# A change to a kernel

A Trainium2 kernel in raw Bass. Each change is traced through the code before it is run; then its result is given, and at the end why.

## The inputs

From the reference program:

~~~python
kernel_name = 'mk_metaformer_d1_conv_nchw1024_r2_adc235'
~~~

The reference program's inputs, by name, type and shape:

~~~text
x: float32 [4, 512, 24, 24]
L0_conv_global_token: float32 [1, 1, 128]
L0_conv_in_proj_w: float32 [512, 128]
L0_conv_conv_w: float32 [256, 4]
L0_conv_conv_b: float32 [256]
L0_conv_x_proj_w: float32 [40, 256]
L0_conv_dt_proj_w: float32 [256, 8]
L0_conv_dt_proj_b: float32 [256]
L0_conv_A_log: float32 [256, 16]
L0_conv_D: float32 [256]
L0_conv_out_proj_w: float32 [128, 256]
L0_ffn_memory_tokens: float32 [256, 128, 512]
L0_ffn_memory_router: float32 [512, 256]
~~~

## The kernel

This version passes the check below. Parts that the changes do not touch are left out, as marked.

~~~python
from contextlib import ExitStack
import concourse.bass as bass
from concourse import mybir
from concourse.bass import ds
F32 = mybir.dt.float32
BF16 = mybir.dt.bfloat16
U32 = mybir.dt.uint32
ACT = mybir.ActivationFunctionType
ALU = mybir.AluOpType
P = 128
BATCH, DIM, HH, WW = 4, 512, 24, 24
Q = DIM // P
HALVES = 2
NS = 16
RANK = 8
TAPS = 4
HIST = TAPS - 1
ROWS = 4
CHUNKS = HH // ROWS
TOK = ROWS * WW
T = TOK * Q
UNITS = CHUNKS * BATCH
SLOT = HIST + T
TOPK = 8
MEM, MT = 256, 128
BC = 2 * NS
PARTS = 3
DTROW = PARTS * BC
XROWS = DTROW + RANK
XP_M = XROWS
NEG_LIMIT = -44.0
EXP_LIMIT = 1.0e19
EPS_C, EPS_T = 1e-6, 1e-5
LOG_C, LOG_D, LOG_G, LOG_H = 0.34222454, 1.83313539, 0.33814541, 1.75319741 ** 2
# ... lines 35 to 45 stand in the diff
    return POOL_STATES.index(n)
def build(nc, x, tok, w_in, conv_w, conv_b, xp_w, dt_w, dt_b, a_log, dvec, op_w, mem, router, out):
    ctx = ExitStack()
    with ctx:
        def sb(name, shape, dt=F32):
            return ctx.enter_context(nc.sbuf_tensor(name, shape, dt))
# ... lines 52 to 65 stand in the diff
        XC = sb("XC", [P, Q, TOK]); SQ = sb("SQ", [P, Q, TOK])
        LNV = sb("LNV", [P, TOK]); RSTD = sb("RSTD", [P, TOK])
        XC2 = sb("XC2", [P, Q, TOK]); SQ2 = sb("SQ2", [P, Q, TOK])
        LNV2 = sb("LNV2", [P, TOK]); RSTD2 = sb("RSTD2", [P, TOK])
        GATES = sb("GATES", [P, 4 * HALVES * T])
        SG, SE, SR, SS = (GATES[:, i * HALVES * T:(i + 1) * HALVES * T].rearrange("p (h t) -> p h t", h=HALVES)
# ... lines 72 to 75 left out
        PT = sb("PT", [DTROW, 2, T], BF16)
        PART = sb("PART", [DTROW, T], BF16)
        LESS = sb("LESS", [DTROW, PARTS - 1, DTROW], BF16)
        XDT0 = sb("XDT0", [P, 1])
        XDT = sb("XDT", [P, T])
        WT = sb("WT", [P, HALVES, TAPS, P])
        WZT = sb("WZT", [P, HALVES, P])
        XPT = sb("XPT", [P, HALVES, XP_M])
        DTW = sb("DTW", [P, HALVES, P])
# ... lines 85 to 92 stand in the diff
        LOGB = sb("LOGB", [P, 2])
        WNAT = SCAN[:, 0:512].rearrange("p (k c) -> p k c", k=4)
# ... lines 95 to 100 left out
        TL = SCAN[:, 2312:2314]; TR = SCAN[:, 2576:2578]; TS = SCAN[:, 2578:2580]; TDT = SCAN[:, 2314:2316]; TDU = SCAN[:, 2316:2318]
        UB = SCAN[:, 2320:2576].rearrange("p (k c) -> p k c", k=2)
# ... lines 103 to 109 stand in the diff
        x0s = small[:, 16:32].rearrange("p (q b) -> p q b", q=Q)
        r0 = small[:, 32:36]
        WBC = small[:, 40:72]
# ... lines 113 to 119 left out
        SCO = XC[0:BATCH, :, :].rearrange("p q t -> p (q t)")[:, 0:MEM]
        IDX = sb("IDX", [BATCH, TOPK], U32)
# ... lines 122 to 128 stand in the diff
        w_loaded = sem("w_loaded"); wc_loaded = sem("wc_loaded"); x_loaded = sem("x_loaded")
        x_first = [sem(f"x_first{b}") for b in range(BATCH)]
        ffn_loaded = sem("ffn_loaded")
        const_ready = sem("const_ready")
        zeroed = sem("zeroed"); ident_ready = sem("ident_ready"); sel_ready = sem("sel_ready")
        less_set = sem("less_set")
        set_pe = sem("set_pe"); set_act = sem("set_act"); set_dve = sem("set_dve")
        mean_ready = sem("mean_ready"); xc_ready = sem("xc_ready"); sq_ready = sem("sq_ready")
        var_ready = sem("var_ready"); ln_done = sem("ln_done"); rstd_ready = sem("rstd_ready")
        xn_part = sem("xn_part"); xn_ready = sem("xn_ready")
        conv_ready = sem("conv_ready"); clamped = sem("clamped"); sg_chain = sem("sg_chain")
        sg_ready = sem("sg_ready"); u_ready = sem("u_ready"); xp_ready = sem("xp_ready")
        hi_ready = sem("hi_ready"); res_ready = sem("res_ready"); res2_ready = sem("res2_ready"); mid_ready = sem("mid_ready")
        parts_ready = sem("parts_ready"); dtp_ready = sem("dtp_ready"); sp_chain = sem("sp_chain")
# ... lines 143 to 149 stand in the diff
        sgz_ready = sem("sgz_ready"); gz_ready = sem("gz_ready"); v_ready = sem("v_ready")
        op_ready = sem("op_ready"); x2_ready = sem("x2_ready")
        mean2_ready = sem("mean2_ready"); xc2_ready = sem("xc2_ready"); sq2_ready = sem("sq2_ready")
        var2_ready = sem("var2_ready"); ln2_done = sem("ln2_done"); rstd2_ready = sem("rstd2_ready")
        xh2_done = sem("xh2_done"); out_ready = sem("out_ready"); stored = sem("stored")
# ... lines 155 to 161 stand in the diff
        WEIGH = {(COMB, 0): 0, (COMB, 2): 1, (COMB, 7): 2, (COMB, 14): 3}
        MIX = {(COMB, 1): 0, (COMB, 4): 1, (COMB, 12): 2, (COMB + 1, 0): 3}
# ... lines 164 to 172 left out
        def by_row_parity(ap_qt, r1):
            return ap_qt[:, 2 * r1:2 * r1 + 2, :].rearrange("p r (h w) -> p h w r", w=WW)
        def seq_rows(ap_t, r1):
            return ap_t.rearrange("p (h r w s) -> p h r w s", h=ROWS, r=2, w=WW)[:, :, r1]
        def over_q(ap):
            return ap.unsqueeze(1).broadcast_to([P, Q, TOK])
        def over_halves(ap):
            return ap.unsqueeze(1).broadcast_to([P, HALVES, T])
        def at(J, unit):
            return isinstance(J, int) and J == unit
        def positive(eng, s, v):
            if isinstance(v, int) and v <= 0:
                return
            assert isinstance(v, int) or v.min_val > 0
            eng.wait_ge(s, v)
        def run_units(eng, step, before_conv=None, before_front=None, first_main=None):
            def unit(J, par, main=True, front=True, back=True, conv=True, norm=True):
# ... lines 190 to 212 left out
        def _(sp):
# ... lines 214 to 216 left out
            sp.dma_start(CW[:, :, :], conv_w.rearrange("(k e) t -> e k t", e=P)).then_inc(wc_loaded, 16)
            sp.dma_start(WNAT, w_in.rearrange("(k e) c -> e k c", e=P)).then_inc(wc_loaded, 16)
            sp.dma_start(Xc[:, 0, 0], xv[0, :, 0]).then_inc(x_first[0], 16)
            sp.dma_start(OPNAT, op_w).then_inc(w_loaded, 16)
# ... lines 221 to 227 stand in the diff
                         dt_w.rearrange("(k e) r -> e k r", e=P)).then_inc(w_loaded, 16)
            sp.dma_start(DTNAT[:, :, XROWS:XROWS + 1],
                         dt_b.rearrange("(k e r) -> e k r", e=P, r=1), allow_slow_non_contiguous=True).then_inc(w_loaded, 16)
            for b in range(1, BATCH):
                sp.dma_start(Xc[:, 0, b], xv[0, :, b]).then_inc(x_first[b], 16)
            for c in range(1, CHUNKS):
                for b in range(BATCH):
                    sp.dma_start(Xc[:, c, b], xv[c, :, b]).then_inc(x_loaded, 16)
            def write_rows(f, p):
                sp.wait_ge(hi_ready, f + 1)
# ... lines 238 to 250 stand in the diff
                             unit_seq(k).rearrange("p (q t) -> p q t", q=Q)).then_inc(stored, 16)
            def spread(J, par, front=True):
                load_c(J, par, 1)
                if front:
                    write_rows(J + 1, 1 - par)
# ... lines 256 to 261 stand in the diff
                for k in range(TOPK):
                    m = sp.value_load(IDX[b:b + 1, k:k + 1], min_val=0, max_val=MEM - 1)
                    sp.dma_start(G[b % 2][:, k], mem[ds(m, 1)].rearrange("a t d -> (a t) d"))\
                        .then_inc(g_loaded[b], 16)
            def store_routed(b):
                sp.wait_ge(comb_done, b + 1)
                for c in range(2):
                    sp.dma_start(ov[c, b], unit_seq(c * BATCH + b).rearrange("p (q t) -> p q t", q=Q))\
                        .then_inc(stored, 16)
# ... lines 271 to 276 stand in the diff
                    spread(c * BATCH + b + 1, 1 - b % 2)
                    store(c, b, c * BATCH + b)
            sp.dma_start(RW, router.rearrange("(p q) m -> p q m", q=Q)).then_inc(ffn_loaded, 16)
# ... lines 280 to 282 left out
            sp.wait_ge(idx_ready, 1)
            sp.wait_ge(stored, 16 * (UNITS - 3))
            gather(0)
            store(CHUNKS - 1, 1, UNITS - 3)
# ... lines 287 to 295 stand in the diff
            store_routed(1)
            store(CHUNKS - 1, 2, UNITS - 2)
# ... lines 298 to 300 left out
            sp.wait_ge(stored, 16 * (UNITS + 2 * BATCH))
        @block.gpsimd
        def _(pool):
            pool.memset(DTNAT, 0.0).then_inc(zeroed, 1)
            pool.memset(MEANW[:, :], 1.0 / DIM).then_inc(const_ready, 1)
            pool.memset(IDENT[:, :], 0.0).then_inc(zeroed, 1)
# ... lines 307 to 311 left out
            pool.affine_select(out=IDENT[:, :], in_=IDENT[:, :], compare_op=ALU.not_equal, fill=1.0,
                               base=0, pattern=[[-1, P]], channel_multiplier=1).then_inc(ident_ready, 1)
            pool.memset(XDT0[:, :], 1.0).then_inc(const_ready, 1)
            pool.memset(XDT[:, :], 1.0).then_inc(const_ready, 1)
            pool.memset(ONE4[:, :], 1.0).then_inc(const_ready, 1)
            for b in range(BATCH):
                pool.memset(XN[:, b * SLOT:b * SLOT + HIST - 1], 0.0).then_inc(const_ready, 1)
            pool.wait_ge(w_loaded, 16 * N_WLOADS)
# ... lines 320 to 330 stand in the diff
                fp = kp = 1 - par
                if back and s == 1:
                    pool.wait_ge(sgz_ready, k + 1)
                    pool.tensor_tensor(GZ[:, :, :], GZ[:, :, :], SGZ[:, :, :], ALU.mult).then_inc(gz_ready, 1)
                if main and (s > 0 or prev) or (s == 0 and prev):
                    n1 = (s - 1) % NS
# ... lines 337 to 362 stand in the diff
                        .then_inc(xh2_done, 1)
                if back and s == 14:
# ... lines 365 to 381 stand in the diff
            act.preload_act_table_set("natural_log_exp_and_others")
            act.wait_ge(const_ready, 7)
            def weights():
                act.wait_ge(w_loaded, 16 * N_WLOADS)
                act.activation(A[:, :, :], AE[:, :, :], ACT.Exp).then_inc(set_act, 1)
                act.activation(NCB[:, :], CB_[:, :], ACT.Copy, scale=-1.0)
                act.wait_ge(set_act, 1)
                act.activation(A[:, :, :], A[:, :, :], ACT.Copy, scale=-1.0).then_inc(set_act, 1)
# ... lines 390 to 395 left out
                for h in range(HALVES):
# ... lines 397 to 399 left out
                    act.activation(XPT[:, h, DTROW:XROWS], xp[:, 0:RANK], ACT.Copy)
                    last = act.activation(DTW[DTROW:XROWS + 1, h], PP[DTROW:XROWS + 1, 1, 128 + h * P:256 + h * P],
                                          ACT.Copy)
# ... lines 403 to 409 stand in the diff
                fp = kp = 1 - par
                if conv and s == 15:
                    act.wait_ge(conv_ready, 2 * (J + 2) + 1)
                    positive(act, u_ready, J + 2)
                    act.activation(SG[:, 0], PP[:, 0, 0:T], ACT.Exp, bias=NCB[:, 0:1], scale=-1.0)
                if front and s == 0:
                    act.wait_ge(conv_ready, 2 * f + 2)
# ... lines 417 to 427 stand in the diff
                    act.activation(SS[:, :, :], SR[:, :, :], ACT.Square, bias=LOGB[:, 1:2]).then_inc(r2_ready, 1)
# ... lines 429 to 437 stand in the diff
                    else:
# ... lines 439 to 445 stand in the diff
                    grp = (s // GRP - 1) % GRP
                    unit = J if s > 1 else J - 1
                    act.wait_ge(scan_done, 2 * (N - 1))
# ... lines 449 to 452 left out
                if at(J, -1) and s == 1:
                    act.wait_ge(set_dve, 3)
                    act.activation(TSG, TUC, ACT.Exp, scale=-1.0).then_inc(set_act, 1)
                if at(J, -1) and s == 2:
# ... lines 457 to 459 left out
                    act.activation(TSG, TSG, ACT.Exp, scale=-1.0).then_inc(set_act, 1)
                if at(J, -1) and s == 4:
                    act.wait_ge(set_pe, 4)
                    act.activation(XDT0[DTROW:XROWS, :], DA[DTROW:XROWS, 0, 8:9], ACT.Copy).then_inc(set_act, 1)
                if at(J, -1) and s == 8:
                    act.wait_ge(set_pe, 5)
                    act.activation(TL, DA[:, 0, 40:42], ACT.Abs).then_inc(set_act, 1)
                if at(J, -1) and s == 9:
                    act.wait_ge(set_act, 9)
                    act.activation(TL, TL, ACT.Exp, scale=-1.0).then_inc(set_act, 1)
                    act.wait_ge(set_act, 10)
                    act.activation(TR, TL, ACT.Ln, bias=LOGB[:, 0:1], scale=1.0 / LOG_C).then_inc(set_act, 1)
                    act.wait_ge(set_act, 11)
                    act.activation(TR, TR, ACT.Exp, scale=-1.0).then_inc(set_act, 1)
                if at(J, -1) and s == 12:
                    act.wait_ge(set_dve, 6)
                    act.activation(TR, TL, ACT.Square, scale=1.0 / LOG_C).then_inc(set_act, 1)
# ... lines 477 to 479 left out
                    act.wait_ge(clamped, f + 1)
                    act.activation(SG[:, :, :], SG[:, :, :], ACT.Ln, bias=1.0).then_inc(sg_chain, 1)
# ... lines 482 to 499 stand in the diff
                    act.wait_ge(z_ready, J + 1)
                    positive(act, gz_ready, J)
                    act.activation(SGZ[:, :, :], PPT, ACT.Exp, scale=-1.0).then_inc(sgz_chain, 1)
                    positive(act, v_ready, J)
                    act.activation(GZ[:, :, :], PPT, ACT.Copy).then_inc(z_clamped, 1)
# ... lines 505 to 507 left out
                if back and s == 12:
# ... lines 509 to 512 left out
                    act.activation(RSTD2[:, :], LNV2[:, :], ACT.Exp, scale=-0.5).then_inc(rstd2_ready, 1)
# ... lines 514 to 516 left out
                if at(J, ROUTE) and s == 12:
                    act.wait_ge(f_pe, 2)
                    act.activation(r0, PP[:, 1, 0:BATCH], ACT.Ln, bias=EPST[:, 0:1]).then_inc(f_act, 1)
                    act.wait_ge(f_act, 2)
                    act.activation(r0, r0, ACT.Exp, scale=-0.5).then_inc(f_act, 1)
                if (J, s) in WEIGH:
# ... lines 523 to 526 left out
                    for kk in range(TOPK):
                        last = act.activation(WI[:, b % 3, kk], IDENT[:, :], ACT.Copy,
                                              scale=WBC[:, b * TOPK + kk:b * TOPK + kk + 1])
                    last.then_inc(w_spread, 1)
                if (J, s) in MIXED:
# ... lines 532 to 535 left out
                    act.activation(MIXT, comb_bank(b).rearrange("p (c q) -> p q c", q=Q), ACT.Copy).then_inc(mix_copied, 1)
                if at(J, ROUTE + 1) and s == 12:
                    act.wait_ge(f_dve, 5)
                    act.activation(WEX, TOP, ACT.Exp, bias=NMX, accum_out=WSUM).then_inc(f_act, 1)
# ... lines 540 to 543 left out
                if norm and s == 12:
# ... lines 545 to 548 left out
                    act.activation(RSTD[:, :], LNV[:, :], ACT.Exp, scale=-0.5).then_inc(rstd_ready, 1)
                if main and s == 14:
                    act.wait_ge(ez_clamped, J + 1)
                    act.activation(SGZ[:, :, :], SGZ[:, :, :], ACT.Ln, bias=1.0).then_inc(sgz_chain, 1)
                if main and s == 15:
# ... lines 554 to 560 stand in the diff
            run_units(act, step, before_conv=weights, first_main=first_main)
        @block.tensor
        def _(pe):
            pe.wait_ge(const_ready, 1)
            def weights():
                pe.wait_ge(ident_ready, 1)
                pe.wait_ge(set_dve, 1)
# ... lines 568 to 571 left out
                pe.wait_ge(w_loaded, 16 * N_WLOADS)
                pe.wait_ge(ln_done, 1)
                for h in range(HALVES):
                    pe.transpose(PP[:, 0, h * P:(h + 1) * P], WNAT[:, HALVES + h], IDENT[:, :])
                    pe.transpose(PP[:, 0, 256 + h * P:256 + (h + 1) * P], OPNAT[:, h * P:(h + 1) * P], IDENT[:, :])
                    pe.transpose(PP[:, 1, h * 40:h * 40 + 40], XPNAT[:, h * P:(h + 1) * P], IDENT[0:40, 0:40])
# ... lines 578 to 605 stand in the diff
                if at(J, -2) and s == 13:
                    for h in range(HALVES):
                        last = pe.matmul(DA[:, 0, h:h + 1], WT[:, h, TAPS - 1], TKC, start=True, stop=True)
                    last.then_inc(set_pe, 1)
                if at(J, -1) and s == 3:
                    pe.wait_ge(set_dve, 5)
# ... lines 612 to 616 left out
                if at(J, -1) and s == 7:
                    pe.wait_ge(set_act, 8)
                    for h in range(HALVES):
                        last = pe.matmul(DA[:, 0, 40 + h:41 + h], DTW[DTROW:XROWS + 1, h],
                                         XDT0[DTROW:XROWS + 1, :], start=True, stop=True, tile_position=(DTROW, 0))
                    last.then_inc(set_pe, 1)
# ... lines 623 to 629 stand in the diff
                    if front:
                        pe.wait_ge(u_ready, f + 1)
# ... lines 632 to 634 left out
                if back and s == 9:
                    pe.wait_ge(x2_ready, k + 1)
                    if front:
                        pe.wait_ge(relu_done, f + 1)
# ... lines 639 to 662 left out
                if (J, s) in MIX:
# ... lines 664 to 667 left out
                    if b == 2:
                        pe.wait_ge(z_clamped, UNITS)
# ... lines 670 to 698 left out
                if norm and s == 9:
                    if isinstance(g, int) and g < BATCH:
                        pe.wait_ge(x_first[g], 16)
                    else:
                        pe.wait_ge(x_loaded, 16 * (UNITS - BATCH))
                    if front:
                        pe.wait_ge(relu_done, f + 1)
# ... lines 706 to 723 left out
                if conv and s >= 13:
                    if s == 13:
                        pe.wait_ge(xn_ready, J + 3)
# ... lines 727 to 730 left out
                        elif front:
                            pe.wait_ge(relu_done, f + 1)
# ... lines 733 to 742 left out
                            last.then_inc(conv_ready, 1)
                if front and s == 4:
# ... lines 745 to 763 stand in the diff
            def first_main():
# ... lines 765 to 771 stand in the diff
            dve.wait_ge(wc_loaded, 32)
            for h in range(HALVES):
                for k in range(TAPS):
                    last = dve.tensor_scalar(WSC[:, h * TAPS + k], WNAT[:, h], CW[:, h, k:k + 1], None, ALU.mult)
            last.then_inc(set_dve, 1)
            def weights():
                dve.wait_ge(w_loaded, 16 * N_WLOADS)
# ... lines 779 to 784 stand in the diff
                    rows = slice(part * BC, (part + 1) * BC)
                    for step in range(part):
                        last = dve.tensor_scalar(LESS[rows, step], IDENT[rows, 0:DTROW], -1.0, None, ALU.mult)
                last.then_inc(less_set, 1)
            X0v = X[:, 0:BATCH * T].rearrange("p (b q t) -> p q b t", b=BATCH, q=Q)[:, :, :, 0]
            def add_routed(b):
# ... lines 791 to 796 left out
                dve.tensor_tensor(o1[:, :, 0:rest], unit_x(BATCH + b)[:, :, 0:rest], ps[:, :, TOK - 1:MT], ALU.add)\
                    .then_inc(comb_done, 1)
# ... lines 799 to 806 stand in the diff
                fp = kp = 1 - par
                if back and s == LAG:
                    dve.wait_ge(ysum_done, NS * (k + 1))
                    dve.wait_ge(gz_ready, k + 1)
                    positive(dve, op_ready, k)
                    dve.tensor_tensor(VV[:, :, :], Yp[:, :, 0:T], GZ[:, :, :], ALU.mult).then_inc(v_ready, 1)
                if main:
# ... lines 814 to 820 stand in the diff
                    positive(dve, out_ready, k)
                    dve.tensor_tensor(XC2[:, :, :], unit_x(k), over_q(STAT2), ALU.subtract).then_inc(xc2_ready, 1)
                if norm and s == 10:
# ... lines 824 to 830 stand in the diff
                if front and s == 3:
                    dve.wait_ge(sg_ready, f + 1)
# ... lines 833 to 836 left out
                if main:
                    if s in POOL_STATES:
                        dve.wait_ge(dbu_pool, NPOOL * J + pool_index(s) + 1)
                    else:
                        dve.wait_ge(dbu_dve, NDVE * J + dve_index(s) + 1)
                    dve.wait_ge(car_saved, 4 * J + s // GRP + 1)
                    for h in range(HALVES):
                        dve.wait_ge(da_ready, 2 * N + h + 1)
                        dve.tensor_tensor_scan(HB[:, s % HRING, h], DA[:, h, 0:T], HB[:, s % HRING, h],
                                               CAR[:, ds(J * NS * HALVES + s * HALVES + h, 1)],
                                               ALU.mult, ALU.add).then_inc(scan_done, 1)
                if at(J, -1) and s == 0:
                    dve.wait_ge(set_pe, 3)
                    dve.tensor_tensor(TUC, DA[:, 0, 0:2], CB_[:, :], ALU.add).then_inc(set_dve, 1)
                    dve.wait_ge(set_dve, 2)
                    dve.tensor_scalar(TUC, TUC, NEG_LIMIT, None, ALU.max).then_inc(set_dve, 1)
                if at(J, -1) and s == 3:
                    dve.wait_ge(set_act, 7)
                    dve.tensor_tensor(TU, TUC, TSG, ALU.mult).then_inc(set_dve, 1)
                    dve.wait_ge(set_dve, 4)
                    dve.tensor_copy(UB, TU.unsqueeze(2).broadcast_to([P, HALVES, P])).then_inc(set_dve, 1)
                if at(J, -1) and s == 10:
                    dve.wait_ge(set_act, 12)
                    dve.tensor_tensor(TL, TL, TR, ALU.mult).then_inc(set_dve, 1)
                if at(J, -1) and s == 13:
                    dve.wait_ge(set_act, 14)
                    dve.scalar_tensor_tensor(out=TL, in0=TR, scalar=LOG_D, in1=TL, op0=ALU.add, op1=ALU.mult)\
                        .then_inc(set_dve, 1)
                    dve.wait_ge(set_dve, 7)
                    dve.scalar_tensor_tensor(out=TL, in0=TS, scalar=LOG_H, in1=TL, op0=ALU.add, op1=ALU.mult)\
                        .then_inc(set_dve, 1)
                    dve.wait_ge(set_dve, 8)
                    dve.scalar_tensor_tensor(out=TDT, in0=DA[:, 0, 40:42], scalar=0.0, in1=TL, op0=ALU.max,
# ... lines 870 to 879 stand in the diff
                                                                                      b=BATCH - 1),
                                    CAR[:, 0:NS * HALVES].unsqueeze(1).broadcast_to([P, BATCH - 1, NS * HALVES]))\
# ... lines 882 to 890 left out
                if at(J, ROUTE + 1) and s == 10:
                    dve.wait_ge(f_pe, 3)
                    dve.tensor_copy(SCO, PP[0:BATCH, 1, 0:MEM]).then_inc(f_dve, 1)
# ... lines 894 to 896 left out
                    dve.tensor_scalar(NMX, TOP[:, 0:1], -1.0, None, ALU.mult).then_inc(f_dve, 1)
                    dve.max_index(IDX[:, :], TOP, SCO).then_inc(idx_ready, 1)
                if at(J, ROUTE + 1) and s == 13:
# ... lines 900 to 902 left out
                    dve.tensor_scalar(WNM, WEX, WRC, None, ALU.mult).then_inc(f_dve, 1)
# ... lines 904 to 907 left out
                if at(J, ROUTE + 1) and s == 15:
                    dve.wait_ge(f_pe, 4)
                    dve.tensor_copy(WBC, PP[:, 1, 0:BATCH * TOPK]).then_inc(f_dve, 1)
                if (J, s) in ADD:
                    add_routed(ADD[(J, s)])
                if back and s == 5:
                    dve.wait_ge(op_ready, k + 1)
                    for r1 in range(2):
# ... lines 916 to 931 stand in the diff
          "L0_conv_x_proj_w", "L0_conv_dt_proj_w", "L0_conv_dt_proj_b", "L0_conv_A_log", "L0_conv_D",
# ... lines 933 to 948 left out
~~~

## The check

Each version is built for the chip and then run in the instruction-level simulator with its race detector on. The run must end, and the outputs must be finite and agree with the reference within bounds. A version can fail by a data race, a semaphore race, a deadlock, NaN or inf, wrong values, a read of memory that it has not written, or a refusal by the build. The simulator fills memory that was never written with NaN and refuses most reads of bytes that still belong to an earlier tile.

## Change 1, to the kernel above

~~~diff
--- before.py
+++ after.py
@@ -35,11 +35,13 @@
 POOL_STATES = (3, 5, 7, 9)
 NPOOL = len(POOL_STATES)
 NDVE = NS - NPOOL
-HRING, MRING, CRING = 8, 4, 8
+HRING, MRING, CRING = 8, 4, 4
 LAG = 3
 GRP = 4
 GROUPS = NS // GRP
 XROW0 = 64
+HP = P // 2
+PAIRS = NS // 2
 def dve_index(n):
     return sum(1 for m in range(n) if m not in POOL_STATES)
 def pool_index(n):
@@ -52,14 +54,16 @@
         def sem(name):
             return ctx.enter_context(nc.semaphore(name))
         X = sb("X", [P, UNITS * T])
-        XN = sb("XN", [P, (UNITS + BATCH) * SLOT])
+        XN = sb("XN", [P, UNITS * SLOT])
         CAR = sb("CAR", [P, (UNITS + BATCH) * NS * HALVES])
         SCAN = sb("SCAN", [P, (HRING + MRING) * HALVES * T])
         HB = SCAN[:, 0:HRING * HALVES * T].rearrange("p (r h t) -> p r h t", r=HRING, h=HALVES)
         M = SCAN[:, HRING * HALVES * T:].rearrange("p (r h t) -> p r h t", r=MRING, h=HALVES)
-        UDT = sb("UDT", [P, 6 * HALVES * T])
-        UDTv = UDT[:, :].rearrange("p (k r h t) -> p k r h t", k=3, r=2, h=HALVES)
-        U, DT, DTU = (UDTv[:, k] for k in range(3))
+        U = sb("U", [P, 2 * HALVES * T])[:, :].rearrange("p (r h t) -> p r h t", r=2, h=HALVES)
+        DTN = sb("DTN", [P, 2 * HALVES * T])
+        DT, DTU = (DTN[:, k * HALVES * T:(k + 1) * HALVES * T].rearrange("p (h t) -> p h t", h=HALVES)
+                   for k in range(2))
+        D4 = sb("D4", [P, 8 * HALVES * T])[:, :].rearrange("p (r k h g t) -> p r k h g t", r=2, k=2, h=HALVES, g=2)
         CS = sb("CS", [P, CRING, T])
         BS = sb("BS", [P, NPOOL, T])
         ROWS_D = nc.dram_tensor("bc_rows", [2, BC, T], F32, kind="Internal").ap()
@@ -85,8 +89,9 @@
         OPT = sb("OPT", [P, HALVES, P])
         DD = sb("DD", [P, HALVES, P])
         IDENT = sb("IDENT", [P, P]); MEANW = sb("MEANW", [P, P])
-        SEL = sb("SEL", [DTROW, NS, P], BF16)
-        A = sb("A", [P, HALVES, NS]); AE = sb("AE", [P, HALVES, NS])
+        SEL = sb("SEL", [DTROW, PAIRS, P], BF16)
+        STK = sb("STK", [P, HP]); TDU4 = sb("TDU4", [P, 2 * HALVES])
+        A = sb("A", [P, 2 * HALVES, PAIRS]); AE = sb("AE", [P, 2 * HALVES, PAIRS])
         CB_ = sb("conv_bias", [P, HALVES]); NCB = sb("minus_conv_bias", [P, HALVES]); DV = sb("DV", [P, HALVES])
         CW = sb("CW", [P, HALVES, TAPS])
         EPSC = sb("EPSC", [P, 1]); EPST = sb("EPST", [P, 1])
@@ -103,7 +108,7 @@
         G = [buf[:, 2 * BATCH * slot:2 * BATCH * slot + TOPK * DIM].rearrange("p (k d) -> p k d", k=TOPK)
              for buf, slot in ((X, T), (XN, SLOT))]
         RW = X[:, 2 * BATCH * T:2 * BATCH * T + Q * MEM].rearrange("p (q m) -> p q m", q=Q)
-        MIXT = DT[:, 0].rearrange("p h t -> p (h t)")[:, 0:DIM].rearrange("p (c q) -> p q c", q=Q)
+        MIXT = DTN[:, 0:DIM].rearrange("p (c q) -> p q c", q=Q)
         WI = GATES[:, :].rearrange("p (b k t) -> p b k t", b=BATCH - 1, t=P)
         small = SQ[:, :, :].rearrange("p q t -> p (q t)")
         x0 = small[:, 0:16].rearrange("p (q b) -> p q b", q=Q)
@@ -122,7 +127,8 @@
         ONE4 = sb("ONE4", [BATCH, P])
         Yp = ctx.enter_context(nc.psum_tensor("Yp", [P, HALVES, 512], F32))
         DA = ctx.enter_context(nc.psum_tensor("DA", [P, HALVES, 512], F32))
-        BB = ctx.enter_context(nc.psum_tensor("BB", [P, 2, 512], F32))
+        BB = ctx.enter_context(nc.psum_tensor("BB", [P, 512], F32))
+        XP = ctx.enter_context(nc.psum_tensor("XP", [P, 512], F32))
         PP = ctx.enter_context(nc.psum_tensor("PP", [P, HALVES, 512], F32))
         STAT = PP[:, 1, 0:TOK]; STAT2 = PP[:, 0, 0:TOK]
         PPT = PP[:, :, 0:T]
@@ -143,7 +149,7 @@
         relu_done = sem("relu_done"); sq_e_ready = sem("sq_e_ready"); cr_ready = sem("cr_ready"); r2_ready = sem("r2_ready"); m1_done = sem("m1_done"); dt_ready = sem("dt_ready"); dtu_ready = sem("dtu_ready")
         b_ready = sem("b_ready"); dbu_dve = sem("dbu_dve"); dbu_pool = sem("dbu_pool")
         rows_written = sem("rows_written")
-        c_loaded = [sem(f"c_loaded{g}") for g in range(2)]; bs_loaded = sem("bs_loaded")
+        c_loaded = [sem(f"c_loaded{g}") for g in range(2)]; bs_loaded = sem("bs_loaded"); d4_loaded = sem("d4_loaded"); tdu4_loaded = sem("tdu4_loaded")
         da_ready = sem("da_ready"); scan_done = sem("scan_done"); car_saved = sem("car_saved")
         m_ready = sem("m_ready"); ysum_done = sem("ysum_done")
         z_ready = sem("z_ready"); z_clamped = sem("z_clamped"); ez_clamped = sem("ez_clamped"); sgz_chain = sem("sgz_chain")
@@ -155,7 +161,7 @@
         f_pe = sem("f_pe"); f_act = sem("f_act"); f_dve = sem("f_dve")
         idx_ready = sem("idx_ready"); g_loaded = [sem(f"g_loaded{b}") for b in range(BATCH)]
         g_used = sem("g_used"); w_spread = sem("w_spread"); mix_copied = sem("mix_copied"); mix_turned = sem("mix_turned"); comb_done = sem("comb_done")
-        N_WLOADS = 8
+        N_WLOADS = 9
         block = ctx.enter_context(nc.Block())
         ROUTE = UNITS - 3
         COMB = UNITS - 1
@@ -221,7 +227,9 @@
             sp.dma_start(XPNAT, xp_w).then_inc(w_loaded, 16)
             sp.dma_start(CB_[:, :], conv_b.rearrange("(k e) -> e k", e=P), allow_slow_non_contiguous=True).then_inc(w_loaded, 16)
             sp.dma_start(DV[:, :], dvec.rearrange("(k e) -> e k", e=P), allow_slow_non_contiguous=True).then_inc(w_loaded, 16)
-            sp.dma_start(AE[:, :, :], a_log.rearrange("(k e) n -> e k n", e=P)).then_inc(w_loaded, 16)
+            for i in range(2):
+                sp.dma_start(AE[i * HP:(i + 1) * HP], a_log[:, i * PAIRS:(i + 1) * PAIRS]
+                             .rearrange("(g d) j -> d g j", d=HP)).then_inc(w_loaded, 16)
             sp.dma_start(TKC, tok.rearrange("a b c -> c (a b)"), allow_slow_non_contiguous=True).then_inc(w_loaded, 16)
             sp.wait_ge(zeroed, 1)
             sp.dma_start(DTNAT[:, :, DTROW:XROWS],
@@ -238,13 +246,25 @@
                 sp.dma_start(ROWS_D[p], XDT[XROW0:DTROW, :]).then_inc(rows_written, 16)
             def load_c(unit, p, gi):
                 positive(sp, m_ready, NS * unit + GRP * (gi - 1))
-                rows = ROWS_D[p, NS + gi * GRP:NS + gi * GRP + GRP]
-                sp.dma_start(CS[:, (gi % 2) * GRP:(gi % 2) * GRP + GRP],
-                             rows.unsqueeze(0).broadcast_to([P, GRP, T])).then_inc(c_loaded[gi % 2], 16)
+                for i in range(2):
+                    rows = ROWS_D[p, NS + i * PAIRS + 2 * gi:NS + i * PAIRS + 2 * gi + 2]
+                    sp.dma_start(CS[i * HP:(i + 1) * HP, (gi % 2) * 2:(gi % 2) * 2 + 2],
+                                 rows.unsqueeze(0).broadcast_to([HP, 2, T])).then_inc(c_loaded[gi % 2], 16)
             def load_b(unit, p):
                 sp.wait_ge(rows_written, 16 * (unit + 1))
-                rows = ROWS_D[p, POOL_STATES[0]:POOL_STATES[-1] + 1:2]
-                sp.dma_start(BS[:, :, :], rows.unsqueeze(0).broadcast_to([P, NPOOL, T])).then_inc(bs_loaded, 16)
+                for i in range(2):
+                    first = i * PAIRS + POOL_STATES[0] // 2
+                    rows = ROWS_D[p, first:first + NPOOL]
+                    sp.dma_start(BS[i * HP:(i + 1) * HP], rows.unsqueeze(0).broadcast_to([HP, NPOOL, T]))\
+                        .then_inc(bs_loaded, 16)
+            def spread_dt(f, p):
+                sp.wait_ge(dtu_ready, f + 1)
+                positive(sp, scan_done, 2 * NS * (f - 1))
+                for g in range(2):
+                    for i in range(2):
+                        sp.dma_start(D4[i * HP:(i + 1) * HP, p, :, :, g].rearrange("p k h t -> p (k h) t"),
+                                     DTN[g * HP:(g + 1) * HP, :].rearrange("p (c t) -> p c t", t=T))\
+                            .then_inc(d4_loaded, 16)
             def store(c, b, k):
                 sp.wait_ge(out_ready, k + 1)
                 sp.dma_start(ov[ds(c, 1), b].rearrange("c p q t -> (c p) q t"),
@@ -256,6 +276,7 @@
                 load_c(J, par, 2)
                 load_c(J, par, 3)
                 if front:
+                    spread_dt(J + 1, 1 - par)
                     load_b(J + 1, 1 - par)
                     load_c(J + 1, 1 - par, 0)
             def gather(b):
@@ -271,6 +292,12 @@
             write_rows(0, 0)
             load_b(0, 0)
             load_c(0, 0, 0)
+            spread_dt(0, 0)
+            sp.wait_ge(set_dve, 10)
+            for g in range(2):
+                for i in range(2):
+                    sp.dma_start(TDU4[i * HP:(i + 1) * HP, g:2 * HALVES:2], TDU[g * HP:(g + 1) * HP],
+                                 allow_slow_non_contiguous=True).then_inc(tdu4_loaded, 16)
             spread(0, 0)
             for c in range(CHUNKS - 1):
                 for b in range(BATCH):
@@ -287,9 +314,9 @@
             load_c(UNITS - 1, 1, 1)
             gather(1)
             load_c(UNITS - 1, 1, 2)
-            load_c(UNITS - 1, 1, 3)
             sp.wait_ge(g_used, 1)
             gather(2)
+            load_c(UNITS - 1, 1, 3)
             sp.wait_ge(g_used, 2)
             gather(3)
             store_routed(0)
@@ -320,11 +347,12 @@
             for b in range(BATCH):
                 pool.tensor_copy(XN[:, b * SLOT + HIST - 1:b * SLOT + HIST], TKC).then_inc(const_ready, 1)
             def selectors():
+                sel = SEL[:, :, :].rearrange("r j (i m) -> r j i m", i=2)
                 pool.memset(SEL[:, :, :], 0.0).then_inc(zeroed, 1)
                 for part in range(PARTS):
                     pool.wait_ge(zeroed, 3 + part)
-                    pool.affine_select(out=SEL[:, :, :], in_=SEL[:, :, :], compare_op=ALU.not_equal, fill=1.0,
-                                       base=-part * BC, pattern=[[-1, NS], [0, P]], channel_multiplier=1)\
+                    pool.affine_select(out=sel, in_=sel, compare_op=ALU.not_equal, fill=1.0, base=-part * BC,
+                                       pattern=[[-1, PAIRS], [-PAIRS, 2], [0, HP]], channel_multiplier=1)\
                         .then_inc(zeroed if part < PARTS - 1 else sel_ready, 1)
             def step(J, par, s, main, front, back, prev, conv, norm):
                 f, k, g, N = J + 1, J - 1, J + 3, NS * J + s
@@ -337,26 +365,30 @@
                     unit1 = J if s else J - 1
                     g1 = n1 // GRP
                     pool.wait_ge(scan_done, 2 * N)
-                    pool.wait_ge(c_loaded[g1 % 2], 16 * (GROUPS // 2 * unit1 + g1 // 2 + 1))
+                    pool.wait_ge(c_loaded[g1 % 2], 32 * (GROUPS // 2 * unit1 + g1 // 2 + 1))
                     positive(pool, ysum_done, N - MRING)
                     pool.tensor_tensor(M[:, n1 % MRING], HB[:, n1 % HRING],
-                                       over_halves(CS[:, n1 % CRING]), ALU.mult).then_inc(m_ready, 1)
+                                       over_halves(CS[:, n1 // 2 % CRING]), ALU.mult).then_inc(m_ready, 1)
                 if front and s == 0:
                     pool.wait_ge(sg_chain, 2 * f + 1)
                     pool.tensor_scalar(SG[:, :, :], SG[:, :, :], EXP_LIMIT, 0.0, ALU.min, ALU.max).then_inc(clamped, 1)
                 if main and s + 2 in POOL_STATES:
                     n2 = s + 2
-                    pool.wait_ge(bs_loaded, 16 * (J + 1))
-                    pool.wait_ge(dtu_ready, J + 1)
+                    pool.wait_ge(bs_loaded, 32 * (J + 1))
+                    pool.wait_ge(d4_loaded, 64 * (J + 1))
                     pool.wait_ge(car_saved, 4 * BATCH + 4 * J + (n2 - HRING) // GRP + 1)
-                    pool.tensor_tensor(HB[:, n2 % HRING], DTU[:, par], over_halves(BS[:, pool_index(n2)]),
+                    pool.tensor_tensor(HB[:, n2 % HRING], D4[:, par, 1, n2 % 2], over_halves(BS[:, pool_index(n2)]),
                                        ALU.mult).then_inc(dbu_pool, 1)
-                if front and s == 11:
+                if front and s == 9:
                     pool.wait_ge(sq_e_ready, f + 1)
                     pool.tensor_tensor(SE[:, :, :], SE[:, :, :], SR[:, :, :], ALU.mult).then_inc(cr_ready, 1)
                 if main and s == 12:
                     pool.wait_ge(sgz_chain, 2 * J + 1)
                     pool.tensor_scalar(SGZ[:, :, :], SGZ[:, :, :], EXP_LIMIT, 0.0, ALU.min, ALU.max).then_inc(ez_clamped, 1)
+                if front and s == 12:
+                    pool.wait_ge(dt_ready, f + 1)
+                    positive(pool, d4_loaded, 64 * f)
+                    pool.tensor_tensor(DTU, DT, U[:, fp], ALU.mult).then_inc(dtu_ready, 1)
                 if back and s == 13:
                     pool.wait_ge(rstd2_ready, k + 1)
                     pool.tensor_tensor(XC2[:, :, :], XC2[:, :, :], over_q(RSTD2[:, :]), ALU.mult)\
@@ -365,17 +397,16 @@
                     pool.wait_ge(xh2_done, k + 1)
                     pool.tensor_tensor(unit_seq(k).rearrange("p (q t) -> p q t", q=Q), XC2[:, :, :], unit_x(k),
                                        ALU.add).then_inc(out_ready, 1)
-                if front and s == 13:
-                    pool.wait_ge(dt_ready, f + 1)
-                    pool.tensor_tensor(DTU[:, fp], DT[:, fp], U[:, fp], ALU.mult).then_inc(dtu_ready, 1)
                 if norm and s == 15:
                     pool.wait_ge(rstd_ready, g + 1)
                     for r1 in range(2):
                         pool.tensor_tensor(seq_rows(unit_seq(g), r1), by_row_parity(XC[:, :, :], r1),
-                                           by_row_parity(over_q(RSTD[:, :]), r1), ALU.mult).then_inc(xn_part, 1)
-                    pool.wait_ge(xn_part, 2 * (g + 1))
-                    pool.tensor_copy(XN[:, ds((g + BATCH) * SLOT, HIST)],
-                                     XN[:, ds(g * SLOT + T, HIST)]).then_inc(xn_ready, 1)
+                                           by_row_parity(over_q(RSTD[:, :]), r1), ALU.mult)\
+                            .then_inc(xn_ready if r1 and g + BATCH >= UNITS else xn_part, 1)
+                    if g + BATCH < UNITS:
+                        pool.wait_ge(xn_part, 2 * (g + 1))
+                        pool.tensor_copy(XN[:, ds((g + BATCH) * SLOT, HIST)],
+                                         XN[:, ds(g * SLOT + T, HIST)]).then_inc(xn_ready, 1)
             run_units(pool, step, before_front=selectors)
         @block.scalar
         def _(act):
@@ -403,7 +434,8 @@
                 last.then_inc(set_act, 1)
             def decay(J, par, n, N, h):
                 positive(act, scan_done, 2 * N - 1 + h)
-                act.activation(DA[:, h, 0:T], DT[:, par, h], ACT.Exp, scale=A[:, h, n:n + 1])\
+                act.activation(DA[:, h, 0:T], D4[:, par, 0, n % 2, h], ACT.Exp,
+                               scale=A[:, n % 2 * 2 + h, n // 2:n // 2 + 1])\
                     .then_inc(da_ready, 1)
             def step(J, par, s, main, front, back, prev, conv, norm):
                 f, k, g, N = J + 1, J - 1, J + 3, NS * J + s
@@ -417,11 +449,11 @@
                     act.activation(SG[:, 1], PP[:, 1, 0:T], ACT.Exp, bias=NCB[:, 1:2], scale=-1.0).then_inc(sg_chain, 1)
                 if front and s == 5:
                     act.wait_ge(res_ready, f + 1)
-                    act.activation(PART[:, :], PP[0:DTROW, 1, 0:T], ACT.Copy).then_inc(mid_ready, 1)
+                    act.activation(PART[:, :], XP[0:DTROW, 0:T], ACT.Copy).then_inc(mid_ready, 1)
                 if front and s == 6:
                     act.wait_ge(res2_ready, f + 1)
-                    act.activation(PT[:, fp], PP[0:DTROW, 1, 0:T], ACT.Copy).then_inc(parts_ready, 1)
-                if front and s == 12:
+                    act.activation(PT[:, fp], XP[0:DTROW, 0:T], ACT.Copy).then_inc(parts_ready, 1)
+                if front and s == 10:
                     act.wait_ge(cr_ready, f + 1)
                     act.activation(SR[:, :, :], SE[:, :, :], ACT.Square, scale=1.0 / LOG_C).then_inc(r2_ready, 1)
                     act.wait_ge(r2_ready, 2 * f + 1)
@@ -429,9 +461,9 @@
                 if front and s == 4:
                     act.wait_ge(xp_ready, f + 1)
                     positive(act, parts_ready, f)
-                    act.activation(PART[:, :], PP[0:DTROW, 1, 0:T], ACT.Copy)
+                    act.activation(PART[:, :], XP[0:DTROW, 0:T], ACT.Copy)
                     positive(act, rows_written, 16 * f)
-                    act.activation(XDT[XROW0:XROWS, :], PP[XROW0:XROWS, 1, 0:T], ACT.Copy).then_inc(hi_ready, 1)
+                    act.activation(XDT[XROW0:XROWS, :], XP[XROW0:XROWS, 0:T], ACT.Copy).then_inc(hi_ready, 1)
                 if main:
                     if s < NS - 1:
                         unit, upar, n1 = J, par, s + 1
@@ -439,7 +471,7 @@
                         unit, upar, n1 = J + 1, 1 - par, 0
                     if s < NS - 1 or front:
                         if n1 == 0:
-                            act.wait_ge(dt_ready, unit + 1)
+                            act.wait_ge(d4_loaded, 64 * (unit + 1))
                         decay(unit, upar, n1, N + 1, 0)
                         decay(unit, upar, n1, N + 1, 1)
                 if s % GRP == 1 and (main and s > 1 or prev and s == 1):
@@ -482,18 +514,18 @@
                 if front and s == 2:
                     act.wait_ge(sg_chain, 2 * f + 2)
                     act.activation(SG[:, :, :], SG[:, :, :], ACT.Exp, scale=-1.0).then_inc(sg_ready, 1)
-                if front and s == 8:
+                if front and s == 6:
                     act.wait_ge(dtp_ready, f + 1)
-                    positive(act, dt_ready, f)
+                    positive(act, d4_loaded, 64 * f)
                     act.activation(SE[:, :, :], PPT, ACT.Abs).then_inc(sp_chain, 1)
-                    act.activation(DT[:, fp], PPT, ACT.Relu).then_inc(relu_done, 1)
-                if front and s == 9:
+                    act.activation(DT, PPT, ACT.Relu).then_inc(relu_done, 1)
+                if front and s == 7:
                     act.wait_ge(sp_chain, 3 * f + 1)
                     act.activation(SE[:, :, :], SE[:, :, :], ACT.Exp, scale=-1.0).then_inc(sp_chain, 1)
                     act.wait_ge(sp_chain, 3 * f + 2)
                     act.activation(SR[:, :, :], SE[:, :, :], ACT.Ln, bias=LOGB[:, 0:1], scale=1.0 / LOG_C)\
                         .then_inc(sp_chain, 1)
-                if front and s == 10:
+                if front and s == 8:
                     act.wait_ge(sp_chain, 3 * f + 3)
                     act.activation(SR[:, :, :], SR[:, :, :], ACT.Exp, scale=-1.0).then_inc(sq_e_ready, 1)
                 if main and s == 11:
@@ -554,7 +586,7 @@
                     act.wait_ge(sgz_chain, 2 * J + 2)
                     act.activation(SGZ[:, :, :], SGZ[:, :, :], ACT.Exp, scale=-1.0).then_inc(sgz_ready, 1)
             def first_main():
-                act.wait_ge(dt_ready, 1)
+                act.wait_ge(d4_loaded, 64)
                 act.wait_ge(car_saved, 4 * BATCH)
                 decay(0, 0, 0, 0, 0)
                 decay(0, 0, 0, 0, 1)
@@ -578,28 +610,26 @@
                     last = pe.transpose(PP[0:XROWS + 1, 1, 128 + h * P:256 + h * P], DTNAT[:, h], IDENT[:, :])
                 last.then_inc(set_pe, 1)
             X0v = X[:, 0:BATCH * T].rearrange("p (b q t) -> p q b t", b=BATCH, q=Q)[:, :, :, 0]
-            def spread_b(unit, par, n):
-                before = NDVE * unit + dve_index(n)
-                positive(pe, dbu_dve, before - 1)
-                pe.matmul(BB[:, dve_index(n) % 2, 0:T], SEL[:, n], PT[:, par], start=True, stop=True)\
-                    .then_inc(b_ready, 1)
+            def spread_b(unit, par, pair):
+                positive(pe, dbu_dve, NDVE * unit + dve_index(2 * pair))
+                pe.matmul(BB[:, 0:T], SEL[:, pair], PT[:, par], start=True, stop=True).then_inc(b_ready, 1)
             def step(J, par, s, main, front, back, prev, conv, norm):
                 f, k, g, N = J + 1, J - 1, J + 3, NS * J + s
                 fp = kp = 1 - par
-                if main:
-                    if s + 2 < NS and s + 2 not in POOL_STATES:
-                        spread_b(J, par, s + 2)
-                    elif s + 2 >= NS and front:
-                        spread_b(J + 1, 1 - par, s + 2 - NS)
                 if main and s >= LAG or prev and s < LAG:
                     n3 = (s - LAG) % NS
                     pe.wait_ge(m_ready, N - LAG + 1)
                     if s == LAG:
                         positive(pe, v_ready, J)
-                    for h in range(HALVES):
-                        last = pe.matmul(Yp[:, h, 0:T], IDENT[:, :], M[:, n3 % MRING, h],
-                                         start=n3 == 0, stop=n3 == NS - 1)
+                    for g in range(2):
+                        last = pe.matmul(Yp[g * HP:(g + 1) * HP, n3 % 2, 0:T], STK[:, :], M[:, n3 % MRING, g],
+                                         start=n3 < 2, stop=n3 >= NS - 2, tile_position=(0, g * HP))
                     last.then_inc(ysum_done, 1)
+                if main and s % 2 == 0:
+                    if s + 2 < NS:
+                        spread_b(J, par, s // 2 + 1)
+                    elif front:
+                        spread_b(J + 1, 1 - par, 0)
                 if main and s == 7:
                     for h in range(HALVES):
                         pe.matmul(Yp[:, h, 0:T], DD[:, h], U[:, par, h], start=False, stop=False)
@@ -623,7 +653,7 @@
                 if front and s == 3:
                     pe.wait_ge(u_ready, f + 1)
                     for h in range(HALVES):
-                        last = pe.matmul(PP[0:XROWS, 1, 0:T], XPT[:, h], U[:, fp, h], start=h == 0, stop=h == 1)
+                        last = pe.matmul(XP[0:XROWS, 0:T], XPT[:, h], U[:, fp, h], start=h == 0, stop=h == 1)
                     last.then_inc(xp_ready, 1)
                 if back and s == 4:
                     pe.wait_ge(v_ready, k + 1)
@@ -745,19 +775,17 @@
                     if at(J, -1):
                         pe.wait_ge(less_set, 2)
                     pe.wait_ge(hi_ready, f + 1)
-                    pe.matmul(PP[0:DTROW, 1, 0:T], LESS[:, 0], PART[:, :], start=False, stop=False,
+                    pe.matmul(XP[0:DTROW, 0:T], LESS[:, 0], PART[:, :], start=False, stop=False,
                               skip_group_check=True).then_inc(res_ready, 1)
                 if front and s == 5:
                     pe.wait_ge(mid_ready, f + 1)
-                    pe.matmul(PP[0:DTROW, 1, 0:T], LESS[:, 1], PART[:, :], start=False, stop=True,
+                    pe.matmul(XP[0:DTROW, 0:T], LESS[:, 1], PART[:, :], start=False, stop=True,
                               skip_group_check=True).then_inc(res2_ready, 1)
-                if front and s == 7:
+                if front and s == 5:
                     pe.wait_ge(hi_ready, f + 1)
                     if back:
                         pe.wait_ge(x2_ready, k + 1)
                     for h in range(HALVES):
-                        if h == 1:
-                            pe.wait_ge(parts_ready, f + 1)
                         last = pe.matmul(PP[:, h, 0:T], DTW[DTROW:XROWS + 1, h], XDT[DTROW:XROWS + 1, :],
                                          start=True, stop=True, tile_position=(DTROW, 0))
                     last.then_inc(dtp_ready, 1)
@@ -765,7 +793,6 @@
                 pe.wait_ge(parts_ready, 1)
                 pe.wait_ge(sel_ready, 1)
                 spread_b(0, 0, 0)
-                spread_b(0, 0, 1)
             run_units(pe, step, before_conv=weights, first_main=first_main)
         @block.vector
         def _(dve):
@@ -779,6 +806,7 @@
                 dve.wait_ge(ident_ready, 1)
                 for h in range(HALVES):
                     dve.tensor_scalar(DD[:, h], IDENT[:, :], DV[:, h:h + 1], None, ALU.mult)
+                dve.tensor_tensor(STK[:, :], IDENT[:, 0:HP], IDENT[:, HP:P], ALU.add)
                 dve.memset(LESS[:, :, :], 0.0).then_inc(less_set, 1)
                 dve.wait_ge(less_set, 1)
                 for part in range(1, PARTS):
@@ -799,8 +827,8 @@
             def drive(unit, par, n, N):
                 positive(dve, m_ready, N - HRING + 1)
                 dve.wait_ge(car_saved, 4 * BATCH + 4 * unit + (n - HRING) // GRP + 1)
-                dve.wait_ge(b_ready, NDVE * unit + dve_index(n) + 1)
-                dve.tensor_tensor(HB[:, n % HRING], DTU[:, par], over_halves(BB[:, dve_index(n) % 2, 0:T]), ALU.mult)\
+                dve.wait_ge(b_ready, PAIRS * unit + n // 2 + 1)
+                dve.tensor_tensor(HB[:, n % HRING], D4[:, par, 1, n % 2], over_halves(BB[:, 0:T]), ALU.mult)\
                     .then_inc(dbu_dve, 1)
             def step(J, par, s, main, front, back, prev, conv, norm):
                 f, k, g, N = J + 1, J - 1, J + 3, NS * J + s
@@ -814,7 +842,7 @@
                     if s + 1 < NS and s + 1 not in POOL_STATES:
                         drive(J, par, s + 1, N + 1)
                     elif s + 1 == NS and front:
-                        dve.wait_ge(dtu_ready, J + 2)
+                        dve.wait_ge(d4_loaded, 64 * (J + 2))
                         drive(J + 1, 1 - par, 0, N + 1)
                 if back and s == 10:
                     dve.wait_ge(mean2_ready, k + 1)
@@ -824,7 +852,7 @@
                     dve.wait_ge(mean_ready, g + 1)
                     positive(dve, xn_ready, g)
                     dve.tensor_tensor(XC[:, :, :], unit_x(g), over_q(STAT), ALU.subtract).then_inc(xc_ready, 1)
-                if front and s == 13:
+                if front and s == 11:
                     dve.wait_ge(r2_ready, 2 * f + 1)
                     dve.scalar_tensor_tensor(out=SE[:, :, :], in0=SR[:, :, :], scalar=LOG_D, in1=SE[:, :, :],
                                              op0=ALU.add, op1=ALU.mult).then_inc(m1_done, 1)
@@ -870,10 +898,14 @@
                                              op1=ALU.add).then_inc(set_dve, 1)
                     dve.wait_ge(set_dve, 9)
                     dve.tensor_tensor(TDU, TDT, TU, ALU.mult).then_inc(set_dve, 1)
-                    dve.wait_ge(set_dve, 10)
-                    for h in range(HALVES):
-                        last = dve.tensor_scalar(CAR[:, 0:NS * HALVES].rearrange("p (n h) -> p n h", h=HALVES)
-                                                 [:, :, h], DA[:, 0, 16:32], TDU[:, h:h + 1], None, ALU.mult)
+                if at(J, -1) and s == 15:
+                    dve.wait_ge(tdu4_loaded, 64)
+                    for i in range(2):
+                        for g in range(2 * HALVES):
+                            last = dve.tensor_scalar(
+                                CAR[i * HP:(i + 1) * HP, g:NS * HALVES:2 * HALVES],
+                                DA[i * HP:(i + 1) * HP, 0, 16 + i * PAIRS:16 + (i + 1) * PAIRS],
+                                TDU4[i * HP:(i + 1) * HP, g:g + 1], None, ALU.mult)
                     last.then_inc(set_dve, 1)
                     dve.wait_ge(set_dve, 11)
                     dve.tensor_copy(CAR[:, NS * HALVES:BATCH * NS * HALVES].rearrange("p (b n) -> p b n",
@@ -916,16 +948,16 @@
                         xr = by_row_parity(unit_x(k), r1)
                         last = dve.tensor_tensor(xr, xr, seq_rows(PP[:, 0, 0:T], r1), ALU.add)
                     last.then_inc(x2_ready, 1)
-                if front and s == 13:
+                if front and s == 11:
                     dve.wait_ge(r2_ready, 2 * f + 2)
                     dve.wait_ge(m1_done, 2 * f + 1)
                     dve.scalar_tensor_tensor(out=SE[:, :, :], in0=SS[:, :, :], scalar=LOG_H, in1=SE[:, :, :],
                                              op0=ALU.add, op1=ALU.mult).then_inc(m1_done, 1)
                     dve.wait_ge(relu_done, f + 1)
                     dve.wait_ge(m1_done, 2 * f + 2)
-                    dve.tensor_tensor(DT[:, fp], DT[:, fp], SE[:, :, :], ALU.add).then_inc(dt_ready, 1)
+                    dve.tensor_tensor(DT, DT, SE[:, :, :], ALU.add).then_inc(dt_ready, 1)
             def first_main():
-                dve.wait_ge(dtu_ready, 1)
+                dve.wait_ge(d4_loaded, 64)
                 drive(0, 0, 0, 0)
             run_units(dve, step, before_conv=weights, first_main=first_main)
 _NAMES = ["x", "L0_conv_global_token", "L0_conv_in_proj_w", "L0_conv_conv_w", "L0_conv_conv_b",
~~~

### Trace

1. The diff, hunk by hunk.
- CRING becomes 4; HP=64 and PAIRS=8 are added.
- XN drops to UNITS slots. UDT splits into U (2 slots), DTN (one DT, one DTU) and D4 (2 slots).
- BB becomes one bank and XP takes the other. SEL holds pairs; STK and TDU4 are new; A and AE are [P,4,8].
- MIXT moves to DTN. d4_loaded and tdu4_loaded are added; N_WLOADS is 9.
- SP: AE in two loads, load_c and load_b in halves, spread_dt, the TDU4 loads, and a later last load_c.
- Pool: selectors, M index, B product, earlier cr and DTU, conditional history copy.
- ACT: D4 decay, XP reads, the softplus chain two steps earlier.
- PE: pair spread_b moved after the Y sum, STK sum, dtp at s=5 without its parts_ready wait.
- DVE: STK, drive, CAR setup at s=15, the dt chain at s=11.

2. Does the index map hold together? D4 is "p r k h g t". `D4[:, par, 0, n % 2, h]` therefore takes channel half n%2 and 64-channel group h. `A[:, n % 2 * 2 + h, n // 2]` matches AE's "(g d) j" with g = channel//64 and state i*8+j on partition half i. At n=5, h=1: group 3, pair 2. spread_dt writes D4[i half, p, :, :, g] from DTN[g half]; (k h) merges because the k stride 4T is twice the h stride 2T. DTN order is DT then DTU, so k is right. The map closes.

3. B and C. SEL is 1 where r = 32*part + j + 8i, so BB on partition 64i+m carries B row 8i+pair. BS rows start at i*8+1 and run four, pairs 1..4, matching states 3,5,7,9. C uses slot (n1//2)%4; group gi fills (gi%2)*2 and the next, so pair 2gi lands right. The wait in load_c, m_ready 16*unit+4(gi-1), covers group gi-2's last read of those slots.

4. Semaphore counts. Each C parity gets two 16s per group, two groups per unit: the wait 32*(2*unit+g1//2+1) fits. Can two groups of one parity be in flight together? Group 2 waits m_ready 16u+4, which needs group 0 fully loaded and used, so no. bs_loaded gets 32 per unit. d4_loaded gets 4*16=64 per unit, and the next unit's spread needs dtu_ready, whose Pool instruction waits `positive(pool, d4_loaded, 64 * f)`. No mixed fill arises, which is the danger the Trainium skill's DMA page gives for a shared semaphore. AE's split adds one load: 8+1=9.

5. Single DT: can Relu overwrite it early? ACT at s=6 waits d4_loaded 64*f, so unit f-1's copies have landed, and that also stands behind dt_ready f, which protected SE and SR. D4[p] reuse waits scan_done 32*(f-1): all scans of units up to f-2, which consumed the decays and products from that slot. For f=0 and f=1 no wait is emitted and none is needed.

6. BB single-buffered. spread_b of pair waits dbu_dve 12*unit + dve_index(2*pair). Pair 1 waits 2 (states 0 and 1); pair 2 waits 3 (state 3 belongs to Pool); pair 7 waits 10; the next unit's pair 0 waits 12 more. Every earlier reader is done. b_ready 8*unit+n//2+1 matches one matmul per pair.
Does PE lock with DVE? At PE s=0 the wait needs drive(1), at DVE step 0, which needs b_ready 1 from first_main. At s=14 it needs drive(15) at DVE step 14, with pair 7 issued at PE s=12. DVE step 11 needs ACT s=10, Pool s=9, ACT s=8, ACT s=6 and PE s=5, all earlier than PE s=12. No cycle appears.

7. The removed `pe.wait_ge(parts_ready, f + 1)`: who orders PE's read of PT[1-par] at s=14? dbu_dve reaches 12*(J+1) only after DVE's scans through step 13, which waited da_ready from ACT decays issued after the s=6 copy. The PSUM page of the Trainium skill says ScalarE and VectorE are strict FIFO. The chain also covers XP's next start=True write against ACT's last read. Closed.

8. XP and PP. XP has its own bank: Yp 2, DA 2, BB 1, XP 1, PP 2 make 8. dtp at s=5 overwrites both PP banks: conv readers are behind u_ready, waited at s=3, and the op result is behind x2_ready k+1. DVE produces that at its s=5 from PE's s=4 matmul, so it can arrive. Later PP writers at s=9 wait relu_done, after Abs.

9. The Y sum. `Yp[g*HP:(g+1)*HP, n3 % 2]` with start for n3<2: n3=0 opens bank 0 in quadrants 0,1 then 2,3; n3=1 opens bank 1. The first_mm clear is per bank and quadrant written, so g=1 does not clear g=0. DD at s=7 follows n3=4, both banks open. n3=14 and 15 stop. STK contracts the two state halves. STK is written before less_set on DVE, and PE waits less_set 2 beforehand.

10. Initial carry. Reaching set_dve 10 is WSC 1, TUC 2-3, TU 4, UB 5, TL 6-8, TDT 9, TDU 10, or nine by another reading? TL gets 6, 7 and 8; TDT 9; TDU 10, as the wait says. TDU4 column h*2+g; CAR column 4j+2h+g equals 2n+g at n=2j+h. DA 16:32 is PSUM read by DVE, legal; ACT's first decay waits car_saved 4*BATCH. SP reaches the TDU4 loads after spread_dt(0), needing Pool J=-1 s=12, with no dependence back on SP's later work. HB slot 3 over TDU is written only after car_saved and d4_loaded.

11. XN. For g<20 the copy goes to slot g+4 ≤ 23, in bounds; for g=20..23 the r1=1 product increments xn_ready, still one per unit. Is g an int? SP loops use Python range; the lines of run_units that would show it for Pool are left out, so this stays a small doubt. G[1] ends at 3096+4096=7192, under 24*387=9288.

12. The tail: g_used 1 now precedes the last load_c. Pool needs group 3 of unit 23 at s=13, while MIX for routed batch 0 is at (COMB, 1). No loop shows in the printed lines. MIXT over DTN follows ACT's d4_loaded 64*24 wait.

13. Space. The change is +18432 -6192 -6144 -2048 +256 +16 = +4320 bytes per partition. Visible tensors total roughly 196 KiB against about 208 KiB usable; lines 72-75 and a few others are left out, so the exact total cannot be formed.

14. Weighing: no certain fault found. The riskiest access is PE's read of PT after the lost wait, closed by dbu_dve through da_ready. Remaining doubts are the space total and the type of g, both build matters. The forecast is that the version passes.

Verdict before the run: it passes the check (chance of passing: 75 in 100).

### Result

The version failed with a data race.

~~~text
PsumBankConflict: PSUM bank conflict (core 0): PE WRITE(PP) and the earlier DVE READ(PP) both use PSUM bank 7, partitions 0-31, and nothing orders them: the earlier instruction is DVE instruction #72 and engine PE is only synchronized with DVE instructions through #71.
Prior Instruction I-9960 : DVE TensorTensor wait:S[xn_ready]>=3 out=[dt.float32@XC_set:[[384, 128], [1, 384]]] in=[dt.float32@X_set+1152:[[9216, 128], [1, 384]], dt.float32@PP_set+512:[[1024, 128], [0, 4], [1, 96]]] op=AluOpType.subtract  update:S[xc_ready]++1
Current Instruction I-6926 :  PE Matmult out=[dt.float32@PP_set+512:[[1024, 128], [1, 384]]] in=[dt.float32@XN_set+3:[[9288, 128], [1, 384]], dt.float32@WZT_set+128:[[256, 128], [1, 128]]] start_tensor_calc=True stop_tensor_calc=True tile_size=(128, 128) tile_position=(0, 0)  update:S[z_ready]++1
~~~

## Trying a fix

The message names PE's z matmul of unit 0, writing PP[:, 1], and DVE #72, the `XC` subtraction reading `STAT`, which is PP[:, 1, 0:TOK]. Its wait, xn_ready 3, makes g = 3 and J = 0, at s=10. At PE s=10 `spread_b` of pair 6 waits dbu_dve 8: the drive of state 11, just before the subtraction. The Y sum's m_ready reaches no later. The next B matmul, at s=12, is the first with a later dbu_dve wait, and z likely stands between. The change dropped the odd-step B matmuls with their waits and moved Relu, hence the mean's relu_done, to s=6; the old margin likely lay there. PE needs the subtraction's own count, and xc2_ready for `STAT2` in bank 0. PE s=10 precedes z and follows both mean matmuls.

~~~diff
--- before.py
+++ after.py
@@ -631,4 +631,9 @@
                     elif front:
                         spread_b(J + 1, 1 - par, 0)
+                if main and s == 10:
+                    if norm:
+                        pe.wait_ge(xc_ready, g + 1)
+                    if back:
+                        pe.wait_ge(xc2_ready, k + 1)
                 if main and s == 7:
                     for h in range(HALVES):
~~~

The waits put every later PE write to PP behind both DVE reads. DVE reaches them with B pair 5 from PE s=8, decay 9 from ACT s=8 and the means from PE s=9, so no loop shows. Each count rises once per unit, and the next rise needs a mean matmul issued after the wait. The left-out place of z and another order lost with the odd-step waits, perhaps in the routed tail, remain the risks. Chance of passing: 66 in 100.

The patched version failed with a data race.

~~~text
PsumBankConflict: PSUM bank conflict (core 0): PE WRITE(PP) and the earlier DVE READ(PP) both use PSUM bank 7, partitions 0-31, and nothing orders them: the earlier instruction is DVE instruction #72 and engine PE is only synchronized with DVE instructions through #71. Two engines may not access one 2048-byte PSUM bank within the same 32-partition quadrant at the same time, reads included and whether or not their bytes overlap (here partitions 0-127 on DVE and 0-127 on PE): the bank is one single-ported RAM per partition and the hardware does not arbitrate. On trn2 the NEFF runs to completion and NRT reports TRAINIUM_NC_ERROR_TYPE_PSUM_COLLISION (NRT_EXEC_COMPLETED_WITH_ERR, code 1004), a colliding read can return corrupted data and a colliding Activation or DVE write is mostly dropped; measured for every pairing of a PE write, an Activation read or write and a DVE read or write in one block, clean across quadrants and across banks. Order the two with a semaphore wait, or put them on different banks. (neuron-cc's scheduler fences such pairs, in a pass concourse does not run; Tile ser
~~~

### A second try, on top of the first

The message, cut off at the end, repeats DVE #72, PE through #71. The first cause was wrong about the missing order, and its wait was empty. `step` sets g = J + 3, but the Y sum added to PE runs `for g in range(2)` in the same function and leaves g at 1. In every step with a Y sum, later lines see 1. At J=0, s=10 the added xc_ready wait asked for 2 where unit 3 needs 4; z's own left-out wait likely asks the same, so only dbu_dve 8, drive 11, orders PE. The `x_first[g]` choice at s=9 goes wrong too. A repair must keep the unit's g: rename the loop's index, which restores each wait at once. DVE's carry loop at s=15 rebinds g likewise and is renamed. The first try's waits are dropped.

~~~diff
--- before.py
+++ after.py
@@ -622,7 +622,7 @@
                     if s == LAG:
                         positive(pe, v_ready, J)
-                    for g in range(2):
-                        last = pe.matmul(Yp[g * HP:(g + 1) * HP, n3 % 2, 0:T], STK[:, :], M[:, n3 % MRING, g],
-                                         start=n3 < 2, stop=n3 >= NS - 2, tile_position=(0, g * HP))
+                    for gh in range(2):
+                        last = pe.matmul(Yp[gh * HP:(gh + 1) * HP, n3 % 2, 0:T], STK[:, :], M[:, n3 % MRING, gh],
+                                         start=n3 < 2, stop=n3 >= NS - 2, tile_position=(0, gh * HP))
                     last.then_inc(ysum_done, 1)
                 if main and s % 2 == 0:
@@ -631,9 +631,4 @@
                     elif front:
                         spread_b(J + 1, 1 - par, 0)
-                if main and s == 10:
-                    if norm:
-                        pe.wait_ge(xc_ready, g + 1)
-                    if back:
-                        pe.wait_ge(xc2_ready, k + 1)
                 if main and s == 7:
                     for h in range(HALVES):
@@ -907,9 +902,9 @@
                     dve.wait_ge(tdu4_loaded, 64)
                     for i in range(2):
-                        for g in range(2 * HALVES):
+                        for col in range(2 * HALVES):
                             last = dve.tensor_scalar(
-                                CAR[i * HP:(i + 1) * HP, g:NS * HALVES:2 * HALVES],
+                                CAR[i * HP:(i + 1) * HP, col:NS * HALVES:2 * HALVES],
                                 DA[i * HP:(i + 1) * HP, 0, 16 + i * PAIRS:16 + (i + 1) * PAIRS],
-                                TDU4[i * HP:(i + 1) * HP, g:g + 1], None, ALU.mult)
+                                TDU4[i * HP:(i + 1) * HP, col:col + 1], None, ALU.mult)
                     last.then_inc(set_dve, 1)
                     dve.wait_ge(set_dve, 11)
~~~

With g left at J + 3, PE's mean, variance and z lines again name the right unit and count, as in the passing kernel, so z should stand behind #72. The rename changes no operand and no count. The remaining risk is a second fault that this early stop hid: the later units, the routed tail and the numeric comparison have not yet been reached. No waits are added, and the counts that PE's waits with g in them ask for are again those of the passing kernel, so a new deadlock from the repair itself is unlikely. Chance of passing: 86 in 100.

The patched version passed the check.

The run confirms the pair of renames, not the DVE one alone; no chip ran it. It cures the fault and gives up nothing of the change. Try 1's "the old margin likely lay there" is false: before the change, s=11 waited dbu_dve 8, also drive 11. Its forecast "put every later PE write to PP behind both DVE reads" fails, as the count asked was 2. Try 2's "The rename changes no operand and no count" holds only for the renamed loops: the later PE lines that read g change theirs, and that is the repair. Both tries guessed at z's left-out lines.

## Why change 1 failed

The deciding rule is Python's: a loop variable belongs to the whole function and keeps its last value. Before the change the Y sum ran `for h in range(HALVES)`, which left g alone.

A run on a chip could go wrong too. The PSUM page of the Trainium skill says a TensorE write and a VectorE read in one bank and quadrant at once raise `PSUM_COLLISION` and spoil the read, and the ordering was truly gone.

The trace in hindsight. Step 9 passed over the fault. What it says of the Y sum, on start flags, quadrants and STK, holds, but it did not ask what g is after the loop. The same function's first line binds g to J + 3, and `if norm and s == 9:` reads it afterwards; both lines are printed. Listing the later reads of g in PE's step for J = 0, s = 9 would have shown 1 where 3 belongs. The s = 9 wait would then also take the `x_first` branch for every later unit and skip the `x_loaded` wait (not run as a separate fault).

Step 11 doubted whether g was an int in Pool, where nothing printed rebinds it, and missed the rebinding on PE. Step 10 likewise passed over `for g in range(2 * HALVES)` on DVE, which runs only at J = -1, s = 15, where no printed line reads g afterwards. Step 8 checked PP around dtp and the s = 9 writers only, and never set the z matmul against DVE's STAT read. The final ranking named the PT read as riskiest, and that is not what failed.

To carry over. When an edit adds a loop inside a step function that binds its unit indices at the top, check whether the loop variable reuses one of those names, and recompute every later wait and index in the same call with the value the loop leaves behind.
